# A change to a kernel

A Trainium2 kernel in raw Bass. Each change is traced through the code before it is run; then its result is given, and at the end why.

## The inputs

The reference program's inputs, by name, type and shape:

~~~text
L0_attn_emb: float32 [8, 256, 128]
L0_attn_W1: float32 [128, 128]
L0_attn_W2: float32 [128, 128]
L0_attn_W3: float32 [128, 128]
L0_attn_Wo: float32 [128, 128]
L0_ffn_Wqkv: float32 [6, 128, 3072]
L0_ffn_q_scale: float32 [6, 64]
L0_ffn_k_scale: float32 [6, 64]
L0_ffn_Wo: float32 [6, 1024, 128]
L0_ffn_ln_g: float32 [6, 128]
L0_ffn_ln_b: float32 [6, 128]
L0_ffn_W1: float32 [6, 128, 682]
L0_ffn_b1: float32 [6, 682]
L0_ffn_W2: float32 [6, 341, 128]
L0_ffn_b2: float32 [6, 128]
L0_c: float32 [8, 128]
L0_wmod: float32 [128, 768]
~~~

## The kernel

This version passes the check below. Parts that the changes do not touch are left out, as marked.

~~~python
from contextlib import ExitStack
import concourse.bass as bass
from concourse import mybir
ACT = mybir.ActivationFunctionType
ALU = mybir.AluOpType
AX = mybir.AxisListType
F32 = mybir.dt.float32
BF16 = mybir.dt.bfloat16
F32R = mybir.dt.float32r
P = 128
B, N, E = 8, 256, 128
T = B * N
DEPTH = 6
AH, AD = 8, 16
AG = E // AD
AW = 32
AT = N // AH
H, D = 16, 64
INNER = H * D
W = 32
SPAN = 96
U = N // P
HC = H // 2
VD = D + 1
ON = 66
OW = 96
HID = 341
HT = [(0, 128), (128, 128), (256, HID - 256)]
CH = 512
NC = T // CH
HP = N + 1
NEG = -1e30
CREDIT = 4
C_ID, C_MEAN, C_SUM2, C_MASK, C_ROPE, C_ROPE1 = 0, 128, 256, 384, 384 + 2 * SPAN, 384 + 2 * SPAN + 2 * 4 * D
C_END = C_ROPE1 + AG * AT
L_G, L_B, L_B2, L_BA, L_BG, L_END = 0, 1, 2, 3, 6, 9
def build(nc, xT, w1s, w2s, w3T, woT, cT, wmod, wqkv, scales, wo, params, w1, w2, consts, out):
    with ExitStack() as ctx:
        def sb(name, shape, dt=F32):
            return ctx.enter_context(nc.sbuf_tensor(name, shape, dt))
        def sem(name):
            return ctx.enter_context(nc.semaphore(name))
# ... lines 43 to 76 left out
        def take(at, *shape):
            n = 1
            for s in shape:
                n *= s
            assert at + n <= 15 * 1024
            v = arena[:, at:at + n]
            if len(shape) == 2:
                v = v.rearrange("p (a b) -> p a b", a=shape[0])
            elif len(shape) == 3:
                v = v.rearrange("p (a b c) -> p a b c", a=shape[0], b=shape[1])
            return v
# ... lines 88 to 122 left out
        ps = ctx.enter_context(nc.psum_tensor("ps", [P, 8, 512], F32))
        def pair_of_banks(g):
            return ps[:, 2 * g:2 * g + 2, :]
# ... lines 126 to 131 left out
        f_lower f_upper f_mean f_centred f_squared f_var f_log f_rstd f_normed f_scaled
        f_gate_up f_value_up f_gated f_prod f_down f_done
        w_high w_split rope_ready x_staged x_high x_split q_proj k_proj v_proj squared roped
        normed guarded logged inverted rope_added q_scaled k_scaled q_turned k_turned q_copied k_copied v_copied
# ... lines 136 to 139 left out
        def ln_tensor(pe, src, ready, k):
            for c in range(NC):
                ready(pe, c)
                pe.matmul(ps[:, c, :], mean_w, src[:, c, :], start=True, stop=True).then_inc(s["ln_mean"], 1)
            for c in range(NC):
                pe.wait_ge(s["ln_squared"], NC * k + c + 1)
                pe.matmul(ps[:, 4 + c, :], mean_w, ln_sq[:, c, :], start=True, stop=True).then_inc(s["ln_var"], 1)
        def ln_vector(dve, src, k):
            for c in range(NC):
                dve.wait_ge(s["ln_mean"], NC * k + c + 1)
                dve.tensor_tensor(ln_xc[:, c, :], src[:, c, :], ps[:, c, :], ALU.subtract)\
                   .then_inc(s["ln_centred"], 1)
            for c in range(NC):
                dve.wait_ge(s["ln_rstd"], NC * k + c + 1)
                dve.wait_ge(s["ln_centred"], NC * k + c + 1)
                dve.tensor_tensor(ln_xc[:, c, :], ln_xc[:, c, :], ln_r[:, c, :], ALU.mult)\
                   .then_inc(s["ln_normed"], 1)
        def ln_scalar(act, k):
            for c in range(NC):
                act.wait_ge(s["ln_centred"], NC * k + c + 1)
                act.activation(ln_sq[:, c, :], ln_xc[:, c, :], ACT.Square).then_inc(s["ln_squared"], 1)
            for c in range(NC):
                act.wait_ge(s["ln_var"], NC * k + c + 1)
                act.activation(ln_r[:, c, :], ps[:, 4 + c, :], ACT.Ln, bias=1e-5).then_inc(s["ln_log"], 1)
                act.wait_ge(s["ln_log"], NC * k + c + 1)
                act.activation(ln_r[:, c, :], ln_r[:, c, :], ACT.Exp, scale=-0.5).then_inc(s["ln_rstd"], 1)
        x1_c = x1[:, :].rearrange("p (c t) -> p c t", c=NC)
        credited = """
        f_lower f_upper f_mean f_centred f_squared f_var f_log f_rstd f_normed f_scaled
        f_gate_up f_value_up f_gated f_prod f_down f_done
        w_high w_split rope_ready x_staged x_high x_split q_proj k_proj v_proj squared roped
        normed guarded logged inverted rope_added q_scaled k_scaled q_turned k_turned q_copied k_copied v_copied
# ... lines 172 to 177 left out
        def snap(engine, value):
            return value if isinstance(value, int) else engine.snap(value)
        block = ctx.enter_context(nc.Block())
        @block.sync
        def _(sp):
# ... lines 183 to 190 left out
            with sp.Fori(0, DEPTH) as layer:
# ... lines 192 to 197 left out
                sp.dma_start(wo_sb[:, :, :], wo[layer, :, :].rearrange("(c p) e -> p c e", p=P))\
                  .then_inc(s["w_a_loaded"], 16)
                sp.wait_ge(s["f_done"], CREDIT + NC * layer)
                sp.dma_start(w1_sb[:, :], w1[layer, :, :]).then_inc(s["w_f_loaded"], 16)
                sp.dma_start(w2_sb[:, 0:2, :], w2[layer, 0:256, :].rearrange("(c p) e -> p c e", p=P))\
# ... lines 203 to 215 left out
            def rotate(pair, m):
                n = 2 * pair + m
                for j in range(2):
                    pool.wait_ge(s["roped"], CREDIT + 4 * n + 2 * j + 2)
                    pool.tensor_tensor(t_cos[:, j, :], t_cos[:, j, :], t_sin[:, j, :], ALU.add)\
                        .then_inc(s["rope_added"], 1)
                pool.wait_ge(s["inverted"], CREDIT + n + 1)
                pool.wait_ge(s["rope_added"], CREDIT + 2 * n + 2)
                k = t_cos[:, 1, :].rearrange("p (h d) -> p h d", h=H)
                pool.tensor_tensor(k, k, rnorm[:, H:2 * H].unsqueeze(2).to_broadcast([P, H, D]), ALU.mult)\
                    .then_inc(s["k_scaled"], 1)
            def tables(layer):
                pool.wait_ge(s["w_s_loaded"], 16 * layer + 16)
                pool.wait_ge(s["rope_added"], CREDIT + 32 * layer)
                for m in range(U):
                    pool.tensor_tensor(rope[:, m, :, :],
                                       cst[:, C_ROPE + 4 * D * m:C_ROPE + 4 * D * (m + 1)]
                                       .rearrange("p (k d) -> p k d", k=4), scl[:, :, :], ALU.mult)
                pool.drain().then_inc(s["rope_ready"], 1)
            def split_weights(layer):
                pool.wait_ge(s["w_high"], CREDIT + layer + 1)
                pool.tensor_tensor(wqkv_lo[:, :], wqkv_sb[:, :], wqkv_hi[:, :].bitcast(F32), ALU.subtract)\
                    .then_inc(s["w_split"], 1)
            def layer_body(layer, more):
                first = snap(pool, layer * B)
                with pool.Fori(0, B - 1) as b:
                    pair = pool.snap(first + b)
                    rotate(pair, 1)
                    rotate(pair + 1, 0)
                rotate(first + (B - 1), 1)
                if more:
                    split_weights(layer + 1)
                    tables(layer + 1)
                    rotate(first + B, 0)
# ... lines 250 to 256 left out
        def _(pe):
# ... lines 258 to 264 left out
            def x_ready(pe, c):
                pe.wait_ge(s["x_loaded"], 16)
# ... lines 267 to 280 left out
                                       a_h[:, CH * j:CH * j + CH], start=True, stop=True)
                    mm.then_inc(s["a_proj"], 1)
            for g in range(AG):
                pe.wait_ge(s["a_roped"], AG + g + 1)
                if g >= 2:
                    pe.wait_ge(s["a_k_ready"], g - 1)
                if g == 0:
                    pe.wait_ge(s["a_v_ready"], 16)
                pe.matmul(ps[:, 4 + g % 2, :], sum2_w, a_k[:, g, :], start=True, stop=True)\
                    .then_inc(s["a_summed"], 1)
            pe.wait_ge(s["a_k_ready"], AG)
            pe.wait_ge(s["a_roped"], 2 * AG)
            def a_scores(i, k, half):
                pe.wait_ge(s["a_staged"], 2 * i + 2)
                pe.wait_ge(s["a_exped"], CREDIT + 8 * i - 4 + 4 * half)
                for q in range(4):
                    j, c = 2 * half + q % 2, q // 2
                    mm = pe.matmul(ps[:, j, N * c:N * c + N], a_qs[32 * j:32 * j + 32, k, c, :],
                                   a_ks[32 * j:32 * j + 32, k, :], start=True, stop=True,
                                   tile_position=(32 * j, 0))
                mm.then_inc(s["a_scored"], 1)
            def a_turn(i, half):
                pe.wait_ge(s["a_exped"], CREDIT + 8 * i + 4 * half + 4)
                pe.wait_ge(s["a_pt_ready"], CREDIT + 2 * i + half)
                for q in range(4):
                    for kh in range(2):
                        mm = pe.transpose(ps[:, 4 + q // 2, P * (2 * (q % 2) + kh):][:, 0:P],
                                          a_p[:, 4 * half + q, P * kh:P * kh + P], ident)
                mm.then_inc(s["a_turned"], 1)
            def a_attend(i, k):
                pe.wait_ge(s["a_pt_ready"], CREDIT + 2 * i + 2)
                pe.wait_ge(s["a_v_staged"], i + 1)
                if not (isinstance(i, int) and i == 0):
                    pe.wait_ge(s["a_o_copied"], i)
                for c in range(2):
                    for kh in range(2):
                        for j in range(4):
                            mm = pe.matmul(ps[32 * j:32 * j + 32, 6, P * c:P * c + P], a_vs[:, k, j, kh, :],
                                           a_pt[:, 2 * j + c, kh, :], start=(kh == 0), stop=(kh == 1),
                                           tile_position=(0, 32 * j), skip_group_check=True)
                mm.then_inc(s["a_pv"], 1)
            def a_turn_o(i):
                pe.wait_ge(s["a_o_copied"], i + 1)
                pe.wait_ge(s["a_o_ready"], CREDIT + i)
                for c in range(2):
                    mm = pe.transpose(ps[:, 7, P * c:P * c + P], a_of[:, c, :], ident)
                mm.then_inc(s["a_o_turned"], 1)
            def a_step(i, k, before=True, more=True):
                a_turn(i, 0)
                if more:
                    a_scores(i + 1, 1 - k, 0)
                a_turn(i, 1)
                if more:
                    a_scores(i + 1, 1 - k, 1)
                if before:
                    a_turn_o(i - 1)
                a_attend(i, k)
            a_scores(0, 0, 0)
            a_scores(0, 0, 1)
            a_step(0, 0, before=False)
            a_step(1, 1)
            with pe.Fori(1, AH - 1) as two:
                a_step(pe.snap(2 * two), 0)
                a_step(pe.snap(2 * two + 1), 1)
            a_step(2 * AH - 2, 0)
            a_step(2 * AH - 1, 1, more=False)
            a_turn_o(2 * AH - 1)
            pe.wait_ge(s["a_o_ready"], CREDIT + 2 * AH)
            for b in range(B):
                for c in range(2):
                    mm = pe.matmul(ps[:, b // 2, N * (b % 2) + P * c:][:, 0:P],
                                   a_o[:, b // 2, c, b % 2, :, :].rearrange("p h d -> p (h d)"), a_wo,
                                   start=True, stop=True)
                if b % 2:
                    mm.then_inc(s["a_out_mm"], 1)
            def x1_chunk(pe, c):
                pe.wait_ge(s["x1_ready"], 2 * c + 2)
            ln_tensor(pe, x1_c, x1_chunk, 1)
            def q_k(pair, m):
                n = 2 * pair + m
                pe.wait_ge(s["x_split"], CREDIT + n + 1)
                for j, done in ((0, "q_proj"), (1, "k_proj")):
                    if j == 0:
                        pe.wait_ge(s["q_copied"], CREDIT + n)
                    else:
                        pe.wait_ge(s["k_copied"], CREDIT + 5 * pair + 3 * m)
                    project_in(m, j, 2 * j).then_inc(s[done], 1)
            def project_in(m, j, bank):
                for c in range(2):
                    w = slice(INNER * j + 512 * c, INNER * j + 512 * c + 512)
                    pe.matmul(ps[:, bank + c, :], x_lo[:, m, :], wqkv_hi[:, w], start=True, stop=False)
                for c in range(2):
                    w = slice(INNER * j + 512 * c, INNER * j + 512 * c + 512)
                    pe.matmul(ps[:, bank + c, :], x_hi[:, m, :], wqkv_lo[:, w], start=False, stop=False)
                    mm = pe.matmul(ps[:, bank + c, :], x_hi[:, m, :], wqkv_hi[:, w], start=False, stop=True)
                return mm
            def v(pair, m):
                n = 2 * pair + m
                pe.wait_ge(s["roped"], CREDIT + 4 * n + 2)
                pe.wait_ge(s["squared"], CREDIT + 2 * n + 2)
                project_in(m, 2, 0).then_inc(s["v_proj"], 1)
            def turn_q_k(pair, m, before=False):
                n = 2 * pair + m
                for j, ready, done in ((0, "q_scaled", "q_turned"), (1, "k_scaled", "k_turned")):
                    pe.wait_ge(s[ready], CREDIT + n + 1)
                    if j == 0:
                        pe.wait_ge(s["v_copied"], CREDIT + 7 * pair + 3 + 4 * m)
                    else:
                        pe.wait_ge(s["roped"], CREDIT + 4 * n + 4)
                        pe.wait_ge(s["squared"], CREDIT + 2 * n + 1)
                        if before:
                            pe.wait_ge(s["att_done"], CREDIT + n - 1)
                    for c in range(H // 2):
                        mm = pe.transpose(ps[:, 2 * j + c // 4, P * (c % 4):][:, 0:P],
                                          t_cos[:, j, P * c:P * c + P], ident)
                    mm.then_inc(s[done], 1)
            def scores(pair, m, groups=(0, 1)):
                n = 2 * pair + m
                pe.wait_ge(s["q_copied"], CREDIT + n + 1)
                pe.wait_ge(s["k_copied"], CREDIT + 5 * pair + 3 + 2 * m)
                for g in groups:
                    pe.wait_ge(s["o_copied" if g == 0 else "o_normed"], CREDIT + n * (1 + g))
                    for c in range(2):
                        pe.matmul(ps[:, 4 + 2 * g + c, 0:4 * SPAN], ident_bf[:, :],
                                  mask_bf[:, m, :, :].rearrange("p a b -> p (a b)"),
                                  start=True, stop=False, skip_group_check=True)
                        for hh in range(4):
                            h = HC * g + 2 * hh + c
                            r = D * c
                            for j in range(2):
                                mm = pe.matmul(ps[64 * j:64 * j + 64, 4 + 2 * g + c, SPAN * hh:SPAN * hh + SPAN],
                                               q_t[r:r + D, h // 2, 64 * j:64 * j + 64],
                                               k_t[r:r + D, m, h // 2, j, :],
                                               start=False, stop=(hh == 3), skip_group_check=True,
                                               tile_position=(r, 64 * j))
                    mm.then_inc(s["scored"], 1)
            def turn_p(pair, m):
                n = 2 * pair + m
                for g in range(2):
                    pe.wait_ge(s["exped"], CREDIT + 2 * n + g + 1)
                    pe.wait_ge(s["centred"], CREDIT + 2 * n + g + 1)
                    for hh in range(HC):
                        mm = pe.transpose(ps[0:SPAN, 4 + 2 * g + hh // 4, P * (hh % 4):][:, 0:P],
                                          s_sb[:, g, hh, :], ident)
                    mm.then_inc(s["p_turned"], 1)
            def attend(pair, m):
                n = 2 * pair + m
                pe.wait_ge(s["v_copied"], CREDIT + 7 * pair + 3 + 4 * m)
                for g in range(2):
                    pe.wait_ge(s["p_copied"], CREDIT + 2 * n + g + 1)
                    for hh in range(HC):
                        h = HC * g + hh
                        for j in range(2):
                            mm = pe.matmul(ps[64 * j:64 * j + 64, 4 + 2 * g + hh // 4, OW * (hh % 4):][:, 0:ON],
                                           p_t[0:SPAN, h, 64 * j:64 * j + 64],
                                           v_sb[0:SPAN, m, j, VD * h:VD * h + ON], start=True,
                                           stop=True, skip_group_check=True, tile_position=(0, 64 * j))
                    mm.then_inc(s["attended"], 1)
            def project(pair, m):
                n = 2 * pair + m
                pe.wait_ge(s["o_normed"], CREDIT + 2 * n + 2)
                for c in range(H // 2):
                    mm = pe.transpose(ps[:, 4 + c // 4, P * (c % 4):][:, 0:P], o_n[:, P * c:P * c + P], ident)
                mm.then_inc(s["o_turned"], 1)
            def project_out(n, bank, under=None):
                pe.wait_ge(s["o_copied"], CREDIT + n + 1)
                if bank == 2 and under:
                    pe.wait_ge(s["roped"], CREDIT + 4 * n + 12)
                    pe.wait_ge(s["squared"], CREDIT + 2 * n + 6)
                for c in range(H // 2):
                    mm = pe.matmul(ps[:, bank, 0:P], wo_sb[:, c, :], o_t[:, c, :], start=(c == 0),
                                   stop=(c == H // 2 - 1))
                mm.then_inc(s["projected"], 1)
            def step(pair, m, after, before=True):
                q_k(*after)
                scores(pair, m, (0,))
                v(*after)
                scores(pair, m, (1,))
                if before:
                    project_out(2 * pair + m - 1, 2, True)
                turn_p(pair, m)
                attend(pair, m)
                turn_q_k(*after, before=before)
                project(pair, m)
            def mean(layer, c):
                q = NC * layer + c
                pe.wait_ge(s["f_lower"], CREDIT + q + 1)
                pe.wait_ge(s["f_upper"], CREDIT + q + 1)
                pe.wait_ge(s["f_centred"], CREDIT + q - 1)
                pe.matmul(ps[:, c % 2, :], mean_w, f_x[:, c % 2, :], start=True, stop=True)\
                  .then_inc(s["f_mean"], 1)
            def variance(layer, c):
                q = NC * layer + c
                pe.wait_ge(s["f_squared"], CREDIT + q + 1)
                pe.wait_ge(s["f_log"], CREDIT + q - 1)
                pe.matmul(ps[:, 2 + c % 2, :], mean_w, f_sq[:, c % 2, :], start=True, stop=True)\
                  .then_inc(s["f_var"], 1)
            def last_step(layer, pair):
                scores(pair, 1)
                project_out(2 * pair, 2)
                mean(layer, 0)
                mean(layer, 1)
                turn_p(pair, 1)
                pe.wait_ge(s["att_done"], CREDIT + 2 * pair + 1)
                variance(layer, 0)
                variance(layer, 1)
                attend(pair, 1)
                mean(layer, 2)
                project(pair, 1)
                project_out(2 * pair + 1, 6)
                variance(layer, 2)
            def feed_forward(layer, more):
                first = NC * layer
                def gate_up(c, i):
                    at, size = HT[i]
                    k = 3 * c + i
                    pe.wait_ge(s["f_gated"], CREDIT + 3 * first + k - 1)
                    pe.matmul(ps[0:size, 4 + k % 2, :], w1_sb[:, HID + at:HID + at + size], f_xn[:, c, :],
                              start=True, stop=True).then_inc(s["f_gate_up"], 1)
                def value_up(c, i):
                    at, size = HT[i]
                    pe.wait_ge(s["f_prod"], CREDIT + 3 * first + 3 * c + i)
                    pe.matmul(ps[0:size, 6, :], w1_sb[:, at:at + size], f_xn[:, c, :],
                              start=True, stop=True).then_inc(s["f_value_up"], 1)
                def down(c, i):
                    at, size = HT[i]
                    pe.wait_ge(s["f_prod"], CREDIT + 3 * first + 3 * c + i + 1)
                    if i == 0:
                        pe.wait_ge(s["f_done"], CREDIT + first + c)
                    mm = pe.matmul(ps[:, 7, :], w2_sb[0:size, i, :], f_a[0:size, i, :],
                                   start=(i == 0), stop=(i == 2))
                    if i == 2:
                        mm.then_inc(s["f_down"], 1)
                pe.wait_ge(s["w_f_loaded"], 64 * layer + 64)
                for c in range(NC):
                    if c == 3 and more:
                        pe.wait_ge(s["w_split"], CREDIT + layer + 2)
                        pe.wait_ge(s["w_a_loaded"], 16 * layer + 32)
                        pe.wait_ge(s["f_centred"], CREDIT + first + NC)
                        pe.wait_ge(s["f_log"], CREDIT + first + NC)
                        q_k(layer * B + B, 0)
                    pe.wait_ge(s["f_scaled"], CREDIT + first + c + 1)
                    gate_up(c, 0)
                    gate_up(c, 1)
                    if c:
                        down(c - 1, 2)
                    else:
                        pe.wait_ge(s["att_done"], CREDIT + 16 * layer + 16)
                    value_up(c, 0)
                    if c == 3 and more:
                        v(layer * B + B, 0)
                    gate_up(c, 2)
                    value_up(c, 1)
                    down(c, 0)
                    value_up(c, 2)
                    down(c, 1)
                    if c == 0:
                        mean(layer, 3)
                    if c == 1:
                        variance(layer, 3)
                down(NC - 1, 2)
                if more:
                    turn_q_k(layer * B + B, 0)
            def layer_body(layer, more):
                first = snap(pe, layer * B)
                step(first, 0, (first, 1), before=False)
                step(first, 1, (first + 1, 0))
                with pe.Fori(1, B - 1) as b:
                    pair = pe.snap(first + b)
                    step(pair, 0, (pair, 1))
                    step(pair, 1, (pair + 1, 0))
                last = snap(pe, first + (B - 1))
                step(last, 0, (last, 1))
                last_step(layer, last)
                feed_forward(layer, more)
            pe.wait_ge(s["zeroed"], 3)
            pe.wait_ge(s["bf_ready"], 2)
            pe.wait_ge(s["w_split"], CREDIT + 1)
            pe.wait_ge(s["w_a_loaded"], 16)
            q_k(0, 0)
            v(0, 0)
            turn_q_k(0, 0)
            with pe.Fori(0, DEPTH - 1) as layer:
                layer_body(layer, True)
            layer_body(DEPTH - 1, False)
        @block.scalar
        def _(act):
            act.preload_act_table_set("natural_log_exp_and_others")
            act.wait_ge(s["mod_loaded"], 32)
            act.activation(a_sil, a_cT, ACT.Exp, scale=-1.0).then_inc(s["silu_e"], 1)
            act.wait_ge(s["mod_mm"], 1)
            act.activation(mod[:, :, :].rearrange("p k b -> p (k b)"), ps[:, 7, 0:6 * B], ACT.Copy)\
               .then_inc(s["mod_ready"], 1)
            ln_scalar(act, 0)
            def round_weights(layer):
                act.wait_ge(s["w_q_loaded"], 16 * layer + 16)
                act.wait_ge(s["v_proj"], CREDIT + 16 * layer)
                act.activation(wqkv_hi[:, :], wqkv_sb[:, :], ACT.Copy).then_inc(s["w_high"], 1)
            round_weights(0)
            act.wait_ge(s["a_v_mm"], 1)
            act.wait_ge(s["a_zeroed"], 1)
            for a in range(4):
                for r in range(4):
                    act.activation(a_v[32 * r:32 * r + 32, :, :, :, 0:AD]
                                   .rearrange("p j (u a) k d -> p (j u) a k d", a=4)[:, :, a, :, :],
                                   ps[32 * a:32 * a + 32, 4:8, :]
                                   .rearrange("p b (u k r d) -> p (b u) k r d", u=4, k=2, r=4)[:, :, :, r, :],
                                   ACT.Copy).then_inc(s["a_v_ready"], 1)
            for g in range(AG):
                act.wait_ge(s["a_summed"], g + 1)
                act.activation(a_k[:, g, :], ps[:, 4 + g % 2, :], ACT.Copy).then_inc(s["a_k_ready"], 1)
            def a_exps(i, half):
                act.wait_ge(s["a_negated"], 2 * i + half + 1)
                act.wait_ge(s["a_turned"], CREDIT + 2 * i - 1 + half)
                for q in range(4):
                    k = 4 * half + q
                    act.activation(a_p[:, k, :], ps[:, 2 * half + q // 2, N * (q % 2):][:, 0:N], ACT.Exp,
                                   bias=a_nmax[:, k:k + 1], scale=AH ** -0.5).then_inc(s["a_exped"], 1)
            def a_copy_p(i, half):
                act.wait_ge(s["a_turned"], CREDIT + 2 * i + half + 1)
                act.wait_ge(s["a_pv"], CREDIT + i)
                act.activation(a_pt[:, 4 * half:4 * half + 4, :, :].rearrange("p a b c -> p (a b c)"),
                               ps[:, 4:6, :].rearrange("p a b -> p (a b)"), ACT.Copy)\
                   .then_inc(s["a_pt_ready"], 1)
            def a_stage_v(i, k):
                act.wait_ge(s["a_pv"], CREDIT + i - 1)
                act.activation(a_vs[:, k, :, :, :].rearrange("p j k d -> p j (k d)"),
                               a_v[:, :, bass.ds(i, 1), :, :].rearrange("p j i k d -> p j (i k d)"), ACT.Copy)\
                   .then_inc(s["a_v_staged"], 1)
            def a_step(i, k, more=True):
                a_exps(i, 0)
                a_exps(i, 1)
                a_copy_p(i, 0)
                if more:
                    a_stage_v(i + 1, 1 - k)
                a_copy_p(i, 1)
            act.wait_ge(s["a_v_ready"], 16)
            a_stage_v(0, 0)
            a_step(0, 0)
            a_step(1, 1)
            with act.Fori(1, AH - 1) as two:
                a_step(act.snap(2 * two), 0)
                a_step(act.snap(2 * two + 1), 1)
            a_step(2 * AH - 2, 0)
            a_step(2 * AH - 1, 1, more=False)
            ln_scalar(act, 1)
            def squares(pair, m):
                n = 2 * pair + m
                act.wait_ge(s["k_proj"], CREDIT + n + 1)
                act.wait_ge(s["normed"], CREDIT + 2 * n)
                act.activation(sq[:, 1, :], pair_of_banks(1).rearrange("p a b -> p (a b)"),
                               ACT.Square).then_inc(s["squared"], 1)
                act.wait_ge(s["roped"], CREDIT + 4 * n + 2)
                act.activation(sq[:, 0, :], pair_of_banks(0).rearrange("p a b -> p (a b)"),
                               ACT.Square).then_inc(s["squared"], 1)
            def inverse_norms(pair, m):
                n = 2 * pair + m
                act.wait_ge(s["guarded"], CREDIT + n + 1)
                act.activation(norml[:, :], norm2[:, :], ACT.Ln, scale=2.0 ** 24).then_inc(s["logged"], 1)
                act.wait_ge(s["logged"], CREDIT + n + 1)
                act.wait_ge(s["q_scaled"], CREDIT + n)
                act.wait_ge(s["k_scaled"], CREDIT + n)
                act.activation(rnorm[:, :], norml[:, :], ACT.Exp, scale=-0.5, bias=8.317766166719343)\
                   .then_inc(s["inverted"], 1)
            def copy_q_k(pair, m):
                n = 2 * pair + m
                act.wait_ge(s["q_turned"], CREDIT + n + 1)
                act.wait_ge(s["scored"], CREDIT + 2 * n)
                act.activation(q_t.rearrange("p a b -> p (a b)"),
                               pair_of_banks(0).rearrange("p a b -> p (a b)"), ACT.Copy)\
                   .then_inc(s["q_copied"], 1)
                act.wait_ge(s["k_turned"], CREDIT + n + 1)
                src = pair_of_banks(1).rearrange("p a (b c) -> p (a b) c", b=4)
                act.activation(k_t[:, m, :, :, 0:64], src.rearrange("p b (j k) -> p b j k", j=2), ACT.Copy)\
                   .then_inc(s["k_copied"], 1)
                act.activation(k_t[:, m, :, 1, 64:SPAN], src[:, :, 32:64], ACT.Copy).then_inc(s["k_copied"], 1)
                if m == 0:
                    act.activation(k_t[:, 1, :, 0, 64:SPAN], src[:, :, P - W:P], ACT.Copy)\
                       .then_inc(s["k_copied"], 1)
            def copy_v(pair, m, parts):
                if 0 in parts:
                    act.wait_ge(s["v_proj"], CREDIT + 2 * pair + m + 1)
                    act.wait_ge(s["attended"], CREDIT + 4 * pair - 2 * (1 - m))
                for k in parts:
                    half, there, here, rows = ((0, 0, 0, 64), (1, 0, 64, 64), (1, 64, 32, 32))[k]
                    act.activation(v_sb[there:there + rows, m, half, 0:H * VD]
                                   .rearrange("p (h d) -> p h d", h=H)[:, :, 0:D],
                                   pair_of_banks(0)[here:here + rows].rearrange("p a (b c) -> p (a b) c", b=8),
                                   ACT.Copy).then_inc(s["v_copied"], 1)
            def copy_v_before(pair):
                act.wait_ge(s["attended"], CREDIT + 4 * pair)
                act.wait_ge(s["v_copied"], CREDIT + 7 * pair + 3)
                act.activation(v_sb[64:96, 1, 0, 0:H * VD].rearrange("p (h d) -> p h d", h=H)[:, :, 0:D],
                               v_sb[32:64, 0, 1, 0:H * VD].rearrange("p (h d) -> p h d", h=H)[:, :, 0:D],
                               ACT.Copy).then_inc(s["v_copied"], 1)
            def exps(pair, m, g):
                n = 2 * pair + m
                act.wait_ge(s["centred"], CREDIT + 2 * n + g + 1)
                v = s_sb[:, g, :, :].rearrange("p h k -> p (h k)")
                act.activation(v, v, ACT.Exp).then_inc(s["exped"], 1)
            def copy_p(pair, m, g):
                n = 2 * pair + m
                act.wait_ge(s["p_turned"], CREDIT + 2 * n + g + 1)
                act.wait_ge(s["attended"], CREDIT + 2 * n)
                act.activation(p_t[0:SPAN, HC * g:HC * g + HC, :].rearrange("p a b -> p (a b)"),
                               pair_of_banks(2 + g)[0:SPAN].rearrange("p a b -> p (a b)"), ACT.Copy)\
                   .then_inc(s["p_copied"], 1)
            def copy_o(pair, m):
                n = 2 * pair + m
                act.wait_ge(s["o_turned"], CREDIT + n + 1)
                act.wait_ge(s["projected"], CREDIT + n)
                act.activation(o_t.rearrange("p a b -> p (a b)"),
                               pair_of_banks(2).rearrange("p a b -> p (a b)"), ACT.Copy)\
                   .then_inc(s["o_copied"], 1)
            def step(pair, m, after):
                squares(*after)
                copy_v(*after, (0, 1))
                exps(pair, m, 0)
                exps(pair, m, 1)
                copy_p(pair, m, 0)
                copy_p(pair, m, 1)
                inverse_norms(*after)
                copy_v(*after, (2,))
                copy_q_k(*after)
                copy_o(pair, m)
                if m == 1:
                    copy_v_before(pair + 1)
            def shift(layer, c):
                act.wait_ge(s["att_done"], CREDIT + 16 * layer + 4 * c + 4)
                act.wait_ge(s["f_centred"], CREDIT + NC * layer + c - 1)
                act.activation(f_x[64:128, c % 2, :].rearrange("p (b t) -> p b t", b=2),
                               h1_b[64:128, 2 * c:2 * c + 2, 0:N], ACT.Copy).then_inc(s["f_upper"], 1)
            def square(layer, c):
                q = NC * layer + c
                act.wait_ge(s["f_centred"], CREDIT + q + 1)
                act.wait_ge(s["f_normed"], CREDIT + q - 1)
                act.activation(f_sq[:, c % 2, :], f_xn[:, c, :], ACT.Square).then_inc(s["f_squared"], 1)
            def inverse_deviation(layer, c):
                q = NC * layer + c
                act.wait_ge(s["f_var"], CREDIT + q + 1)
                act.activation(f_sq[:, c % 2, :], ps[:, 2 + c % 2, :], ACT.Ln, bias=1e-5).then_inc(s["f_log"], 1)
                act.wait_ge(s["f_log"], CREDIT + q + 1)
                act.activation(f_sq[:, c % 2, :], f_sq[:, c % 2, :], ACT.Exp, scale=-0.5)\
                   .then_inc(s["f_rstd"], 1)
            def last_step(layer, pair, more):
                shift(layer, 0)
                shift(layer, 1)
                exps(pair, 1, 0)
                exps(pair, 1, 1)
                if more:
                    round_weights(layer + 1)
                square(layer, 0)
                square(layer, 1)
                copy_p(pair, 1, 0)
                copy_p(pair, 1, 1)
                shift(layer, 2)
                inverse_deviation(layer, 0)
                inverse_deviation(layer, 1)
                copy_o(pair, 1)
                square(layer, 2)
                inverse_deviation(layer, 2)
                shift(layer, 3)
            def gates(layer, c, tiles=(0, 1, 2)):
                for i in tiles:
                    size = HT[i][1]
                    k = 3 * c + i
                    act.wait_ge(s["f_gate_up"], CREDIT + 3 * NC * layer + k + 1)
                    act.wait_ge(s["f_prod"], CREDIT + 3 * NC * layer + k - 2)
                    act.activation(f_g[0:size, i, :], ps[0:size, 4 + k % 2, :], ACT.Gelu,
                                   bias=par[0:size, L_BG + i:L_BG + i + 1]).then_inc(s["f_gated"], 1)
            def feed_forward(layer, more):
                act.wait_ge(s["attended"], CREDIT + 32 * layer + 32)
                gates(layer, 0)
                square(layer, 3)
                gates(layer, 1)
                act.preload_act_table_set("natural_log_exp_and_others")
                inverse_deviation(layer, 3)
                gates(layer, 2)
                if more:
                    squares(layer * B + B, 0)
                gates(layer, 3, (0, 1))
                if more:
                    copy_v(layer * B + B, 0, (0, 1))
                gates(layer, 3, (2,))
                if more:
                    copy_v(layer * B + B, 0, (2,))
                    act.preload_act_table_set("natural_log_exp_and_others")
                    inverse_norms(layer * B + B, 0)
                    copy_q_k(layer * B + B, 0)
                    copy_v_before(layer * B + B)
            def layer_body(layer, more):
                first = snap(act, layer * B)
                with act.Fori(0, B - 1) as b:
                    pair = act.snap(first + b)
                    step(pair, 0, (pair, 1))
                    step(pair, 1, (pair + 1, 0))
                last = snap(act, first + (B - 1))
                step(last, 0, (last, 1))
                last_step(layer, last, more)
                feed_forward(layer, more)
            act.wait_ge(s["zeroed"], 3)
            act.preload_act_table_set("natural_log_exp_and_others")
            squares(0, 0)
            copy_v(0, 0, (0, 1))
            inverse_norms(0, 0)
            copy_v(0, 0, (2,))
            copy_q_k(0, 0)
            copy_v_before(0)
            with act.Fori(0, DEPTH - 1) as layer:
                act.preload_act_table_set("natural_log_exp_and_others")
                layer_body(layer, True)
            act.preload_act_table_set("natural_log_exp_and_others")
            layer_body(DEPTH - 1, False)
        @block.vector
        def _(dve):
            for name in credited:
                dve.sem_inc(s[name], CREDIT)
            dve.wait_ge(s["silu_e"], 1)
            dve.tensor_scalar(a_sil, a_sil, 1.0, None, ALU.add).then_inc(s["silu_1"], 1)
            dve.wait_ge(s["silu_1"], 1)
            dve.reciprocal(a_sil, a_sil).then_inc(s["silu_r"], 1)
            dve.wait_ge(s["silu_r"], 1)
            dve.tensor_tensor(a_sil, a_sil, a_cT, ALU.mult).then_inc(s["silu_ready"], 1)
            dve.wait_ge(s["const_loaded"], 16)
            dve.tensor_copy(ident_bf[:, :], ident).then_inc(s["bf_ready"], 1)
            dve.tensor_copy(mask_bf[:, :, :, :],
                            cst[:, C_MASK:C_MASK + U * SPAN].rearrange("p (m k) -> p m k", m=U)
                            .unsqueeze(2).to_broadcast([P, U, 4, SPAN])).then_inc(s["bf_ready"], 1)
            dve.wait_ge(s["mod_ready"], 1)
            for n, k in enumerate((2, 5)):
                dve.tensor_scalar(gate[:, n, :], mod[:, k, :], 0.25, None, ALU.max).then_inc(s["gate_abs"], 1)
                dve.wait_ge(s["gate_abs"], 2 * n + 1)
                dve.scalar_tensor_tensor(gate[:, n, :], mod[:, k, :], -1.0, gate[:, n, :], ALU.mult, ALU.max)\
                   .then_inc(s["gate_abs"], 1)
                dve.tensor_scalar(mod[:, k, :], mod[:, k, :], 0.0, 2.0, ALU.is_ge, ALU.mult)\
                   .then_inc(s["gate_sign"], 1)
            dve.wait_ge(s["gate_sign"], 2)
            dve.wait_ge(s["gate_abs"], 4)
            for n, k in enumerate((2, 5)):
                dve.scalar_tensor_tensor(gate[:, n, :], mod[:, k, :], -1.0, gate[:, n, :], ALU.add, ALU.mult)\
                   .then_inc(s["gate_sign"], 1)
            for k in (1, 4):
                dve.tensor_scalar(mod[:, k, :], mod[:, k, :], 1.0, None, ALU.add).then_inc(s["gate_sign"], 1)
            dve.wait_ge(s["gate_sign"], 6)
            dve.wait_ge(s["x_loaded"], 16)
            ln_vector(dve, x1_c, 0)
            xc = ln_xc.rearrange("p c t -> p (c t)")
            for b in range(B):
                dve.wait_ge(s["ln_normed"], b // 2 + 1)
                dve.tensor_scalar(a_h[:, N * b:N * b + N], xc[:, N * b:N * b + N], mod[:, 1, b:b + 1],
                                  mod[:, 0, b:b + 1], ALU.mult, ALU.add).then_inc(s["ln_scaled"], 1)
            dve.wait_ge(s["ln_scaled"], B)
            tab = cst[:, C_ROPE1:C_ROPE1 + AG * AT].rearrange("p (g t) -> p g t", g=AG)
            for n, dst in enumerate((a_q, a_k)):
                for g in range(AG):
                    i = n * AG + g
                    dve.wait_ge(s["a_proj"], i + 1)
                    dve.tensor_tensor(dst[:, g, :].rearrange("p (i t) -> p i t", t=AT),
                                      ps[:, i % 4, :].rearrange("p (i t) -> p i t", t=AT),
                                      tab[:, g, :].unsqueeze(1).to_broadcast([P, CH // AT, AT]), ALU.mult)\
                       .then_inc(s["a_roped"], 1)
            def a_stage(i, k):
                if not isinstance(i, int) or i >= 2:
                    dve.wait_ge(s["a_scored"], CREDIT + 2 * i - 2)
                dve.tensor_copy(a_qs[:, k, :, :].rearrange("p c (g t) -> p c g t", g=AG),
                                a_q[:, :, bass.ds(AT * i, AT)].rearrange("p g (c t) -> p c g t", c=2))\
                   .then_inc(s["a_staged"], 1)
                dve.tensor_copy(a_ks[:, k, :].rearrange("p (g t) -> p g t", g=AG),
                                a_k[:, :, bass.ds(AT * i, AT)]).then_inc(s["a_staged"], 1)
            def a_maximum(i, half):
                dve.wait_ge(s["a_scored"], CREDIT + 2 * i + half + 1)
                mx = a_max[:, 4 * half:4 * half + 4]
                dve.tensor_reduce(mx, ps[:, 2 * half:2 * half + 2, :].rearrange("p a (b c) -> p (a b) c", b=2),
                                  AX.X, ALU.max).then_inc(s["a_maxed"], 1)
                dve.wait_ge(s["a_maxed"], 2 * i + half + 1)
                dve.wait_ge(s["a_exped"], CREDIT + 8 * i - 4 + 4 * half)
                dve.tensor_scalar(a_nmax[:, 4 * half:4 * half + 4], mx, -AH ** -0.5, None, ALU.mult)\
                   .then_inc(s["a_negated"], 1)
            def a_copy_o(i):
                dve.wait_ge(s["a_pv"], CREDIT + i + 1)
                dve.tensor_copy(a_of[:, :, :], ps[:, 6, 0:2 * P].rearrange("p (c q) -> p c q", c=2))\
                   .then_inc(s["a_o_copied"], 1)
            def a_normalise(i):
                dve.wait_ge(s["a_o_turned"], i + 1)
                o = ps[:, 7, 0:2 * P].rearrange("p (c j d) -> p c j d", c=2, j=4)
                dve.reciprocal(a_rden[:, :, :], o[:, :, :, AD]).then_inc(s["a_recip"], 1)
                dve.wait_ge(s["a_recip"], i + 1)
                dve.tensor_tensor(a_o_i[:, :, :, bass.ds(i, 1), :].rearrange("p j c i d -> p c j (i d)"),
                                  o[:, :, :, 0:AD], a_rden[:, :, :].unsqueeze(3).to_broadcast([P, 2, 4, AD]),
                                  ALU.mult).then_inc(s["a_o_ready"], 1)
            def a_step(i, k, before=True, more=True, stage=True):
                if more:
                    a_maximum(i + 1, 0)
                    a_maximum(i + 1, 1)
                if before:
                    a_normalise(i - 1)
                if stage:
                    a_stage(i + 2, k)
                a_copy_o(i)
# ... lines 880 to 901 left out
            def modulate(b):
                dve.wait_ge(s["ln_normed"], NC + b // 2 + 1)
                dve.tensor_scalar(h0[:, HP * b + 1:HP * b + HP], xc[:, N * b:N * b + N], mod[:, 4, b:b + 1],
                                  mod[:, 3, b:b + 1], ALU.mult, ALU.add).then_inc(s["h0_ready"], 1)
# ... lines 906 to 918 left out
            def norms(pair, m):
                n = 2 * pair + m
                for j in (1, 0):
                    dve.wait_ge(s["squared"], CREDIT + 2 * n + 2 - j)
                    dve.wait_ge(s["logged"], CREDIT + n)
                    dve.tensor_reduce(norm2[:, H * j:H * j + H], sq[:, j, :].rearrange("p (h d) -> p h d", h=H),
                                      AX.X, ALU.add).then_inc(s["normed"], 1)
                dve.wait_ge(s["normed"], CREDIT + 2 * n + 2)
                dve.tensor_scalar(norm2[:, :], norm2[:, :], 1e-24, None, ALU.max).then_inc(s["guarded"], 1)
            def centre(pair, m, g):
                n = 2 * pair + m
                dve.wait_ge(s["scored"], CREDIT + 2 * n + g + 1)
                src = pair_of_banks(2 + g)[:, :, 0:4 * SPAN].rearrange("p a (h k) -> p a h k", h=4)
                mx = rmax[:, HC * g:HC * g + HC].rearrange("p (h a) -> p a h", a=2)
                dve.tensor_reduce(mx, src, AX.X, ALU.max)\
                   .then_inc(s["maxed"], 1)
                dve.wait_ge(s["maxed"], CREDIT + 2 * n + g + 1)
                dve.wait_ge(s["p_turned"], CREDIT + 2 * n)
                dve.tensor_tensor(s_sb[:, g, :, :].rearrange("p (h a) k -> p a h k", a=2), src,
                                  mx.unsqueeze(3).to_broadcast([P, 2, 4, SPAN]), ALU.subtract).then_inc(s["centred"], 1)
            def normalise(pair, m, g):
                n = 2 * pair + m
                dve.wait_ge(s["attended"], CREDIT + 2 * n + g + 1)
                o = pair_of_banks(2 + g)[:, :, 0:4 * OW].rearrange("p a (h k) -> p a h k", h=4)
                rd = rden[:, HC * g:HC * g + HC].rearrange("p (a h) -> p a h", a=2)
                dve.reciprocal(rd, o[:, :, :, D]).then_inc(s["recip"], 1)
                dve.wait_ge(s["recip"], CREDIT + 2 * n + g + 1)
                dve.wait_ge(s["o_turned"], CREDIT + n)
                dve.tensor_tensor(o_n[:, HC * D * g:HC * D * (g + 1)]
                                  .rearrange("p (a h d) -> p a h d", a=2, h=4), o[:, :, :, 0:D],
                                  rd.unsqueeze(3).to_broadcast([P, 2, 4, D]), ALU.mult)\
                   .then_inc(s["o_normed"], 1)
            def residual(n, b, m, bank=2):
                col = b * HP + (1 + P * m)
                dve.wait_ge(s["projected"], CREDIT + n + 1)
                dve.tensor_tensor(h1[:, bass.ds(col, P)], ps[:, bank, 0:P], h0[:, bass.ds(col, P)], ALU.add)\
                   .then_inc(s["att_done"], 1)
            def stage(b, n, m):
                col = b * HP + P * m
                dve.tensor_scalar(x_u[0:64, m, :], h0[0:64, bass.ds(col + 1, P)], 1.0, None, ALU.mult)\
                   .then_inc(s["x_staged"], 1)
                dve.tensor_scalar(x_u[64:128, m, :], h0[64:128, bass.ds(col, P)], 1.0, None, ALU.mult)\
                   .then_inc(s["x_staged"], 1)
                dve.wait_ge(s["x_staged"], CREDIT + 2 * n + 2)
                dve.tensor_copy(x_hi[:, m, :], x_u[:, m, :]).then_inc(s["x_high"], 1)
                dve.wait_ge(s["x_high"], CREDIT + n + 1)
                dve.tensor_tensor(x_lo[:, m, :], x_u[:, m, :], x_hi[:, m, :].bitcast(F32), ALU.subtract)\
                   .then_inc(s["x_split"], 1)
            def scale_q(pair, m):
                n = 2 * pair + m
                dve.wait_ge(s["inverted"], CREDIT + n + 1)
                dve.wait_ge(s["rope_added"], CREDIT + 2 * n + 1)
                q = t_cos[:, 0, :].rearrange("p (h d) -> p h d", h=H)
                dve.tensor_tensor(q, q, rnorm[:, 0:H].unsqueeze(2).to_broadcast([P, H, D]), ALU.mult)\
                   .then_inc(s["q_scaled"], 1)
            def step(pair, b, m, after, before=True, ahead=True):
                rope_products(*after)
                centre(pair, m, 0)
                centre(pair, m, 1)
                if before:
                    residual(2 * pair + m - 1, b if m else b - 1, 1 - m)
                norms(*after)
                scale_q(*after)
                normalise(pair, m, 0)
                normalise(pair, m, 1)
                if ahead:
                    dve.wait_ge(s["v_proj"], CREDIT + 2 * pair + m + 1)
                    stage(b + 1, 2 * pair + m + 2, m)
            def shift(layer, c):
                q = NC * layer + c
                dve.wait_ge(s["att_done"], CREDIT + 16 * layer + 4 * c + 4)
                dve.wait_ge(s["f_centred"], CREDIT + q - 1)
                dve.tensor_copy(f_x[0:64, c % 2, :].rearrange("p (b t) -> p b t", b=2),
                                h1_b[0:64, 2 * c:2 * c + 2, 1:HP]).then_inc(s["f_lower"], 1)
            def subtract_mean(layer, c):
                dve.wait_ge(s["f_mean"], CREDIT + NC * layer + c + 1)
                dve.tensor_tensor(f_xn[:, c, :], f_x[:, c % 2, :], ps[:, c % 2, :], ALU.subtract)\
                   .then_inc(s["f_centred"], 1)
            def divide(layer, c):
                q = NC * layer + c
                dve.wait_ge(s["f_rstd"], CREDIT + q + 1)
                dve.wait_ge(s["f_centred"], CREDIT + q + 1)
                dve.tensor_tensor(f_xn[:, c, :], f_xn[:, c, :], f_sq[:, c % 2, :], ALU.mult)\
                   .then_inc(s["f_normed"], 1)
                dve.wait_ge(s["f_normed"], CREDIT + q + 1)
                dve.tensor_scalar(f_xn[:, c, :], f_xn[:, c, :], par[:, L_G:L_G + 1], par[:, L_B:L_B + 1],
                                  ALU.mult, ALU.add).then_inc(s["f_scaled"], 1)
# ... lines 1006 to 1023 left out
            def feed_forward(layer, more):
                first = NC * layer
                def product(c, i):
                    size = HT[i][1]
                    k = 3 * first + 3 * c + i
                    dve.wait_ge(s["f_gated"], CREDIT + k + 1)
                    dve.wait_ge(s["f_value_up"], CREDIT + k + 1)
                    dve.wait_ge(s["f_down"], CREDIT + first + c)
                    dve.scalar_tensor_tensor(f_a[0:size, i, :], ps[0:size, 6, :],
                                             par[0:size, L_BA + i:L_BA + i + 1], f_g[0:size, i, :],
                                             ALU.add, ALU.mult).then_inc(s["f_prod"], 1)
                def add(c):
                    dve.wait_ge(s["f_down"], CREDIT + first + c + 1)
                    dve.scalar_tensor_tensor(h0_b[:, 2 * c:2 * c + 2, 1:HP],
                                             ps[:, 7, :].rearrange("p (b t) -> p b t", b=2), par[:, L_B2:L_B2 + 1],
                                             h1_b[:, 2 * c:2 * c + 2, 1:HP], ALU.add, ALU.add)\
                       .then_inc(s["f_done"], 1)
                dve.wait_ge(s["attended"], CREDIT + 32 * layer + 32)
                for c in range(NC):
                    for i in range(3):
                        product(c, i)
                        if c == 1 and i < 2 and more:
                            if i == 0:
                                dve.wait_ge(s["f_done"], CREDIT + first + 1)
                                dve.wait_ge(s["v_proj"], CREDIT + 16 * layer + 16)
                            stage(0, 16 * layer + 16 + i, i)
# ... lines 1050 to 1061 left out
                    if not more:
                        dve.wait_ge(s["f_done"], CREDIT + first + c + 1)
                        for b in (2 * c, 2 * c + 1):
                            dve.scalar_tensor_tensor(x1[:, N * b:N * b + N], h0[:, HP * b + 1:HP * b + HP],
                                                     gate[:, 1, b:b + 1], x1[:, N * b:N * b + N],
                                                     ALU.mult, ALU.add).then_inc(s["final_done"], 1)
            def layer_body(layer, more):
                first = snap(dve, layer * B)
                step(first, 0, 0, (first, 1), before=False)
                step(first, 0, 1, (first + 1, 0))
                with dve.Fori(1, B - 1) as b:
                    pair = dve.snap(first + b)
                    step(pair, b, 0, (pair, 1))
                    step(pair, b, 1, (pair + 1, 0))
                last = snap(dve, first + (B - 1))
                step(last, B - 1, 0, (last, 1), ahead=False)
                last_step(layer, last)
                feed_forward(layer, more)
# ... lines 1080 to 1096 left out
def constants():
# ... lines 1098 to 1125 left out
    both = np.concatenate([np.cos(fr), np.sin(fr) * sign], -1).reshape(AT, AG, 2 * AD)
    c[:, C_ROPE1:] = np.tile(both.transpose(2, 1, 0).reshape(2 * AD, AG * AT), (4, 1))
    return c
def kernel(**inputs):
# ... lines 1130 to 1134 left out
    def stacked(w):
        w = w.reshape(AG, AD // 2, 2, E)
        return np.stack([w, w[:, :, ::-1]], 1).reshape(AG * 2 * AD, E).T
    def tiles(b):
        return np.pad(b, ((0, 0), (0, 3 * P - HID))).reshape(DEPTH, 3, P).transpose(0, 2, 1)
# ... lines 1140 to 1160 left out
    args = [nc.dram_tensor(n, a.shape, mybir.dt.from_np(a.dtype), kind="ExternalInput").ap()
            for n, a in arrays.items()]
    out = nc.dram_tensor("out", (E, T), F32, kind="ExternalOutput").ap()
# ... lines 1164 to 1167 left out
~~~

## The check

Each version is built for the chip and then run in the instruction-level simulator with its race detector on. The run must end, and the outputs must be finite and agree with the reference within bounds. A version can fail by a data race, a semaphore race, a deadlock, NaN or inf, wrong values, a read of memory that it has not written, or a refusal by the build. The simulator fills memory that was never written with NaN and refuses most reads of bytes that still belong to an earlier tile.

## Change 1, to the kernel above

~~~diff
--- before.py
+++ after.py
@@ -453,9 +453,8 @@
                 mm.then_inc(s["projected"], 1)
             def step(pair, m, after, before=True):
                 q_k(*after)
-                scores(pair, m, (0,))
+                scores(pair, m)
                 v(*after)
-                scores(pair, m, (1,))
                 if before:
                     project_out(2 * pair + m - 1, 2, True)
                 turn_p(pair, m)
@@ -543,6 +542,7 @@
                     turn_q_k(layer * B + B, 0)
             def layer_body(layer, more):
                 first = snap(pe, layer * B)
+                pe.wait_ge(s["f_done"], CREDIT + NC * layer)
                 step(first, 0, (first, 1), before=False)
                 step(first, 1, (first + 1, 0))
                 with pe.Fori(1, B - 1) as b:
@@ -694,13 +694,13 @@
                    .then_inc(s["o_copied"], 1)
             def step(pair, m, after):
                 squares(*after)
-                copy_v(*after, (0, 1))
                 exps(pair, m, 0)
+                copy_v(*after, (0,))
                 exps(pair, m, 1)
                 copy_p(pair, m, 0)
                 copy_p(pair, m, 1)
                 inverse_norms(*after)
-                copy_v(*after, (2,))
+                copy_v(*after, (1, 2))
                 copy_q_k(*after)
                 copy_o(pair, m)
                 if m == 1:
~~~

### Trace

1. Hunks in order.
 - PE `step`: `scores(pair, m)` issues groups 0 and 1 together, before `v(*after)`. It touches banks 4-7 (scores), banks 0-1 (v) and `scored`, `v_proj`.
 - PE `layer_body`: new `pe.wait_ge(s["f_done"], CREDIT + NC * layer)`.
 - ACT `step`: `copy_v` is split as (0,) after `exps(.., 0)` and (1, 2) after `inverse_norms`. It touches banks 0-1, `v_sb` and `v_copied`.

2. Does group 1 need anything that `v(*after)` supplied? Its waits are `q_copied` CREDIT+n+1, `k_copied`, and `o_normed` CREDIT+2n. Tile n=0 needs 4, which is the credit. Tile n=5 needs 14, reached when DVE has run `normalise` for both groups of tile 4, in the previous DVE step. None of these waits on v of tile n+1, so no cycle opens here.

3. What in banks 6-7 did v's wait on `roped` CREDIT+4n+2 also order? In a middle trip the only earlier readers are `normalise(.., 1)`: the reciprocal, whose `recip` wait precedes the multiply, and the multiply itself, which increments `o_normed`. Group 1 waits for it directly.

4. At a layer boundary the previous users are different: `value_up` in bank 6 and `down` in bank 7. For layer 1, tile 16, `o_normed` 4+32 was reached before that feed-forward, so it orders nothing. Bank 7 is read by DVE `add(3)`, which increments `f_done`. Formerly v's `roped` wait stood between; now the new wait asks for 4+4*1=8, all four `add`s of layer 0. Bank 6 is read by `product`; `down(3, 2)` already waited for `f_prod` CREDIT+12. Banks 4-5 are read by Gelu, and `product` waits `f_gated` before that `f_prod`. The boundary is ordered.

5. Can the `f_done` wait hang? Layer 0 asks for 4, given by `dve.sem_inc(s[name], CREDIT)`, since `f_done` is in `credited`. Layer 5 asks for 24 = 4+20. `add(c)` waits only for `f_down` CREDIT+first+c+1, and PE issues `down(NC - 1, 2)` before `turn_q_k` and the next layer. The calls of `add` lie in the left-out part of `feed_forward`, but SP already waits for the same value before loading that layer's `w1`. DVE's next `step` comes after its `feed_forward`. `f_done` only rises, by DVE alone, so the threshold has one meaning.

6. Layer 0: who last used banks 6-7? ACT reads variance in `ps[:, 4 + c, :]`, then waits `ln_log` for each c before going on; its later `q_copied` is what scores awaits. `a_copy_o` and `a_normalise` were awaited by PE through `a_o_copied` and `a_o_ready`.

7. Does ACT now wait in a circle? Order: squares(after), exps 0, copy_v part 0, exps 1. Exps 0 needs `centred`, hence `scored` of group 0; DVE does `rope_products(*after)` before that, fed by `q_k` and `squares`. Part 0 needs `v_proj`; PE issues v after scores, waiting on `roped` and `squared`, both already upstream. `turn_p` comes after v on PE, so exps 1 behind part 0 holds up nothing that v needs. DVE's `residual` needs `projected`, issued after v. It waits `o_copied` of the previous tile, and rope and square work of after. All move forward.

8. Parts 1 and 2 carry no wait, since `if 0 in parts` skips them. Part 0 ran earlier on the same engine and already passed `v_proj` and `attended`. Could banks 0-1 be overwritten before part 1 reads them? The next writer is `turn_q_k`, which waits `v_copied` CREDIT+7*pair+3+4*m. Pair 0, m=1: 3 from m=0, 1 from `copy_v_before`, 3 now give 7, so all three copies have finished. For m=0 the count is 7*pair+3, again all three.

9. Is part 1 late for a reader of `v_sb`? `attend` of that tile waits the same full count. `copy_v_before(pair + 1)` reads `v_sb[32:64, 0, 1]`, written by part 1, and waits 7*pair+3 for that pair. PE's `attend` of the current tile needs only the previous step's copies. `inverse_norms` ahead of part 1 awaits `guarded`, which needs squares and normalising, not `v_copied`; `scale_q` then needs `inverted`, already issued.

10. Overwrites: `copy_q_k` of after waits `scored` CREDIT+2(n+1), both groups of tile n, before replacing `q_t`. `stage` still awaits `v_proj`. `round_weights` still awaits `v_proj` CREDIT+16*(layer+1), so `wqkv_hi` is safe.

11. No operand or size is new. The riskiest access is group 1's write of bank 7 at a layer start, closed by the new `f_done` wait; the later part 1 copy is closed by the `v_copied` count. The forecast is a pass, with small doubt left by unseen lines.

Verdict before the run: it passes the check (chance of passing: 90 in 100).

### Result

The version passed the check.

## Why change 1 passed

A near version failed with a data race:

~~~text
PsumBankConflict: PSUM bank conflict (core 0): PE WRITE(ps) and the earlier DVE READ(ps) both use PSUM bank 7, partitions 0-31, and nothing orders them: the earlier instruction is DVE instruction #600 and engine PE is only synchronized with DVE instructions through #599.
[cut]
~~~

From that version to this one:

~~~diff
--- before.py
+++ after.py
@@ -543,4 +543,5 @@
             def layer_body(layer, more):
                 first = snap(pe, layer * B)
+                pe.wait_ge(s["f_done"], CREDIT + NC * layer)
                 step(first, 0, (first, 1), before=False)
                 step(first, 1, (first + 1, 0))
~~~

The weakest place is the first tile of a new layer. `add` reads bank 7 through `ps[:, 7, :]` on DVE, and `scores` then writes group 1 into banks 6 and 7. Group 1's own wait, `o_normed` CREDIT + 2n, is 36 for tile 16 and was met before the feed-forward, so it does not cover `add(3)`.

In the passing kernel `v(*after)` stood between the groups. Its wait on `roped` CREDIT + 4n + 2 is met only after DVE has left `feed_forward` and begun the next tile's `rope_products`, hence after `add`. Issuing both groups before `v` removes that order.

The line `pe.wait_ge(s["f_done"], CREDIT + NC * layer)` restores it: for layer 1 it asks for 8, the credit of 4 plus four `add` increments.

The near version differs by that line alone. Its message reports a PE write and an earlier DVE read of bank 7, with PE synchronized only through DVE #599. #600 is likely the read in `add(3)`; the message does not name it.

The rule is in the message. The PSUM page agrees: two engines on one bank and quadrant must be kept apart by a semaphore, or the chip raises `PSUM_COLLISION` when the accesses coincide.

The trace in hindsight. The forecast was right. Step 4 decided it: `f_done` 4+4*1=8 replaces the order that `roped` gave for bank 7, and the near version's message confirms that hazard.

Step 3 is false in "the only earlier readers are `normalise(.., 1)`". DVE `centre(.., 1)` and ACT `copy_p(.., 1)` also read `pair_of_banks(3)`, banks 6 and 7. They are still covered: `turn_p` waits `centred`, `attend` waits `p_copied`, `normalise` waits `attended` and then increments `o_normed`.

Step 5 rested partly on left-out calls of `add`, and step 7 on the unseen `rope_products`. The pass settles both for the simulator: no hang and no race there.

To carry over. When PE work is moved ahead of a block whose wait also ordered an earlier engine's PSUM read, check the bank's last reader at the layer boundary as well as in the steady loop, and find the wait that now covers it.
